# A change to a kernel

A Trainium2 kernel in raw Bass. Each change is traced through the code before it is run; then its result is given, and at the end why.

## The inputs

From the reference program:

~~~python
kernel_name = 'mk_conv_seq_d2_conv_nchw256_r4_748b8f'
~~~

The reference program's inputs, by name, type and shape:

~~~text
x: float32 [4, 64, 32, 32]
L0_conv_W_value: float32 [64, 64]
L0_conv_b_value: float32 [64]
L0_conv_W_off: float32 [64, 64]
L0_conv_b_off: float32 [64]
L0_conv_W_attn: float32 [64, 32]
L0_conv_b_attn: float32 [32]
L0_conv_W_out: float32 [64, 64]
L0_conv_b_out: float32 [64]
L1_conv_move0_bias: float32 [1, 64, 1, 1]
L1_conv_conv_w: float32 [64, 64, 3, 3]
L1_conv_bn_gamma: float32 [64]
L1_conv_bn_beta: float32 [64]
L1_conv_move1_bias: float32 [1, 64, 1, 1]
L1_conv_prelu_a: float32 [64]
L1_conv_move2_bias: float32 [1, 64, 1, 1]
~~~

## The kernel

This version passes the check below. Parts that the changes do not touch are left out, as marked.

~~~python
from contextlib import ExitStack
import numpy as np
import concourse.bass as bass
from concourse import mybir
F32 = mybir.dt.float32
BF16 = mybir.dt.bfloat16
I32 = mybir.dt.int32
ALU = mybir.AluOpType
ACT = mybir.ActivationFunctionType
AX = mybir.AxisListType
B, C, H, W = 4, 64, 32, 32
HEADS, POINTS = 8, 4
HD = C // HEADS
HP = HEADS * POINTS
NQ = H * W
PAIR = 2
G = B // PAIR
P = PAIR * C
YH = 2
RH = H // YH
HALF = RH * W
NCH = HALF // P
TAPS = 4
NT = TAPS * TAPS
TAP0 = -2
ROWS = YH * TAPS
SUMMED = range(ROWS - 1)
DVE_COLUMNS = [2] + [0] * (ROWS - 1)
GPSIMD_LINES = (0, 1)
ORDER = (1, 0, 2, 3)
HATS = [(yh, k) for yh in range(YH) for k in ORDER]
VP = H + TAPS
HW = W // 2
SEG = HW + TAPS - 1
CP = W + 2
K = 3
BN_EPS = 1e-5
# ... lines 38 to 41 left out
NPRM = p_pos + W
def constants():
# ... lines 44 to 56 left out
    rows = np.tile(np.concatenate(rows)[None], (P, 1))
    return np.concatenate([rows, sel.reshape(P, G * P), np.eye(P), avg, diff], 1).astype(np.float32)
def bf16_of(v):
    bits = np.asarray(v, np.float32).view(np.uint32)
    return (bits & np.uint32(0xFFFF0000)).view(np.float32)
def positions_in_parts():
    j = np.arange(W)
    left = (np.linspace(0.0, 1.0, W) * W - 0.5 - j - (j >= W // 2)).astype(np.float32)
    parts = np.zeros((P, W), np.float32)
    for n in range(3):
        parts[n] = bf16_of(left)
        left = left - parts[n]
    assert not left.any()
    return parts
# ... lines 71 to 73 left out
c_sel = c_mid + 2
c_eye = c_sel + G * P
c_avg = c_eye + P
c_dif = c_avg + P
NCONST = c_dif + P
def deformable_attention_then_binary_conv(nc, x, const, w_in, w_out, params, w_conv, w_abs, out):
    ctx = ExitStack()
    with ctx:
        def sb(name, shape, dt=F32):
            return ctx.enter_context(nc.sbuf_tensor(name, shape, dt))
        def sem(name):
            return ctx.enter_context(nc.semaphore(name))
        xs = sb("xs", [P, G, NQ])
        cst = sb("cst", [P, NCONST])
# ... lines 88 to 91 left out
        ones = sb("ones", [P, P])
# ... lines 93 to 97 left out
        wab = sb("wab", [P, K * K * C])
        wcb = sb("wcb", [P, K * K, C], BF16)
        vpad = sb("vpad", [P, G, VP, 2, SEG])
        u = sb("u", [P, 2, YH, HALF])
        tab = sb("tab", [P, 2, 2, HALF])
        hat = sb("hat", [P, YH, 2, TAPS, HALF])
        RY = 2
        ays = sb("ays", [P, RY, HALF])
        lsub = sb("lsub", [P, YH, HALF])
        ex = sb("ex", [P, YH, HALF])
        prob = sb("prob", [P, YH, HALF])
        lmax = sb("lmax", [P, YH, HALF // POINTS])
        lsum = sb("lsum", [P, YH, HALF // POINTS])
        lrec = sb("lrec", [P, YH, HALF // POINTS])
        RA, RAP = 3, 4
        a = sb("a", [P, RA, HALF])
        ap = sb("ap", [P, RAP, HALF])
        PR = 8
        prod = sb("prod", [P, PR, G, HALF])
        over_sum = sb("over", [P, 2 * YH])
        overt = sb("overt", [P, 2, HALF])
        overs = sb("overs", [P, 2, HALF])
        flag = sb("flag", [1, 2])
        flagi = sb("flagi", [1, 1], I32)
        x1 = sb("x1", [P, G, NQ])
        x1n = sb("x1n", [P, HALF])
# ... lines 124 to 129 left out
        def share(i, n, of=spare):
            return of[:, i * NQ:(i + n) * NQ]
# ... lines 132 to 135 left out
        gacc = hat[:].rearrange("p y d k n -> p (y d k n)")[:, 0:G * NQ].rearrange("p (g n) -> p g n", g=G)
        banks = [ctx.enter_context(nc.psum_tensor(f"banks{i}", [P, G, HALF], F32)) for i in range(4)]
        bank = [banks[i // 2][:, i % 2, :] for i in range(8)]
        ps_w = [banks[0], banks[1]]
        ps_out = [bank[4], bank[5]]
        ps_att = bank[6]
        ps_ay = bank[7]
        ps_y = [[bank[6], bank[7]], [bank[0], bank[1]]]
        ps_v = [[bank[0], bank[1]], [bank[5], bank[4]]]
        ps_off = [[bank[5], bank[4]], [bank[4], bank[5]]]
        ps_log = [bank[7], bank[4]]
        ps_flag = bank[6]
        ps_pair = bank[4]
        ps_gatt = [bank[0], bank[1]]
        ps_gw = [[bank[4], bank[5]], [bank[6], bank[7]]]
# ... lines 151 to 160 left out
        s_v = sem("values_ready")
        s_vp = sem("upper_values_stored")
        s_vlow = sem("lower_values_stored")
        s_pos = sem("position_parts_ready")
        s_u = sem("positions_ready")
        s_abs = sem("abs_ready")
        s_hat = sem("hats_ready")
# ... lines 168 to 171 left out
        s_rec = sem("recips_ready")
        s_prob = sem("probs_ready")
        s_att = sem("probs_turned")
        s_ay = sem("ay_ready")
        s_a = sem("tap_weights_ready")
        s_ayc = sem("ay_copied")
        s_ap = sem("gpsimd_tap_weights_ready")
        s_w = sem("spread_ready")
        s_p = sem("products_ready")
        s_s2 = [sem("even_pair_sums_ready"), sem("odd_pair_sums_ready")]
        s_acc = sem("units_projected")
        s_ov1 = sem("over_abs")
        s_ov = sem("over_ready")
        s_fps = sem("flag_summed")
        s_f1 = sem("flag_steps")
# ... lines 187 to 220 left out
        def chunk(t, g, yh):
            return t[:, g, yh * HALF:(yh + 1) * HALF]
        def chunk_of(images, g, yh):
            src = images[PAIR * g:PAIR * (g + 1)].rearrange("b c h w -> (b c) (h w)")
            return src[:, yh * HALF:(yh + 1) * HALF]
        def rows(ap):
            return ap.rearrange("p (y x) -> p y x", x=W)
        def along(ap, d):
            n = ap.shape[1]
            return ap.unsqueeze(1).to_broadcast([P, RH, n]) if d == 0 else ap.unsqueeze(2).to_broadcast([P, n, W])
        def grouped(ap):
            return ap.rearrange("p (n k) -> p n k", k=POINTS)
        def spread_points(ap):
            return ap.unsqueeze(2).to_broadcast([P, HALF // POINTS, POINTS])
        def sel_of(g):
            return cst[:, c_sel + g * P:c_sel + (g + 1) * P]
        def v_window(g, yh, ky, kx):
            y0 = yh * RH + ky + yh
            return vpad[:, g, y0:y0 + RH, :, kx:kx + HW].rearrange("p g y a x -> p g (y a) x")
        def values_of(g, yh):
            y0 = yh * RH - TAP0
            r = vpad[:, g, y0:y0 + RH, 0, -TAP0:]
            return bass.AP(r.tensor, r.offset, [r.ap[0], [2 * SEG, RH], [SEG + TAP0, 2], [1, HW + 1]])
        def both_halves(ap):
            r = rows(ap)
            return bass.AP(r.tensor, r.offset, [r.ap[0], [W, RH], [HW - 1, 2], [1, HW + 1]])
        def by_half_row(ap):
            return ap.rearrange("p g (n x) -> p g n x", x=HW)
        def tap_of(t):
            n, column = divmod(t, TAPS)
            yh, row = divmod(n, TAPS)
            return yh, ORDER[row], ORDER[column]
        def is_gpsimds(t):
            return t % TAPS >= DVE_COLUMNS[t // TAPS]
        def own_index(t):
            return sum(is_gpsimds(k) == is_gpsimds(t) for k in range(t))
        def taps_of(gpsimd):
            return [t for t in range(NT * YH) if is_gpsimds(t) == gpsimd]
        def weights_at(t):
            return ap[:, own_index(t) % RAP, :] if is_gpsimds(t) else a[:, own_index(t) % RA, :]
        def wait_for_hat(engine, yh, k):
            engine.wait_ge(s_hat, HATS.index((yh, k)) + 1)
        def products_done(t, g):
            return t + 1 + (g if t == NT * YH - 1 else 0)
        def units_of(n):
            first = TAPS * n
            if n == ROWS - 1:
                return [("tap", t) for t in range(first, first + TAPS)]
            return [("tap", first + 2), ("tap", first + 3), ("sum", n)]
        UNITS_AFTER = {6: [("tap", 2), ("tap", 3)], 7: [("sum", 0)], 17: [("tap", 15), ("sum", 3)], 18: [], 20: [],
                       21: [("tap", 18), ("tap", 19)], 31: [("tap", 28), ("tap", 29)]}
        for n in range(2, ROWS):
            for column in range(3):
                UNITS_AFTER.setdefault(TAPS * n + column, units_of(n - 1)[column:column + 1])
        UNITS = [unit for n in range(ROWS) for unit in units_of(n)]
        UPPER_UNITS = sum(len(units_of(n)) for n in range(TAPS))
        def units_done(unit, g=G - 1):
            at = UNITS.index(unit)
            return at + 1 + (g if at == len(UNITS) - 1 else 0)
        def final_chunk(n):
            yh, k = divmod(n, G)
            return yh, G - 1 - k
        def quadrant(i, g):
            return slice(i * C, (i + 1) * C), slice((i ^ g) * C, (i ^ g) * C + C)
        block = ctx.enter_context(nc.Block())
        @block.sync
        def _(sp):
            sp.dma_start(prm[:], params).then_inc(s_prm, 16)
            sp.dma_start(chunk(xs, 1, 0), chunk_of(x, 1, 0)).then_inc(s_x[0], 16)
            sp.dma_start(cst[:, 0:c_avg], const[:, 0:c_avg]).then_inc(s_cst, 16)
            for g in range(G):
                sp.dma_start(chunk(xs, g, 1), chunk_of(x, g, 1)).then_inc(s_x[1], 16)
            sp.dma_start(wo[:], w_out).then_inc(s_wo, 16)
            sp.dma_start(wcf[:], w_conv).then_inc(s_late, 16)
            sp.dma_start(wab[:], w_abs).then_inc(s_late, 16)
            sp.dma_start(cst[:, c_avg:], const[:, c_avg:]).then_inc(s_late, 16)
            for n in range(G * YH):
                yh, g = final_chunk(n)
                sp.wait_ge(s_res, n + 1)
                if g == 0:
                    sp.dma_start(chunk_of(out, g, yh), chunk(res, g, yh)).then_inc(s_done, 16)
                else:
                    for i in range(PAIR):
                        rows_in, rows_out = quadrant(i, g)
                        sp.dma_start(chunk_of(out, g, yh)[rows_in], chunk(res, g, yh)[rows_out]).then_inc(s_done, 16)
            sp.wait_ge(s_done, 16 * (1 + PAIR) * YH)
        @block.tensor
        def _(pe):
            def base_positions(yh, d):
                at = pos_b[:, 0:W] if d == 0 else pos_b[:, yh * RH:(yh + 1) * RH]
                pe.matmul(ps_off[yh][d][:], ones_b[:], along(at, d), start=True, stop=False, skip_group_check=True)
            def offsets(yh, d):
                for g in range(G):
                    mm = pe.matmul(ps_off[yh][d][g * C:(g + 1) * C, :], wp[:, d, :], chunk(xs, g, yh), start=False, stop=True,
                                   skip_group_check=True)
                mm.then_inc(s_off, 1)
            def logits_bias(yh):
                pe.matmul(ps_log[yh][:], top_ones[:], prm[:, p_att:p_att + HP].unsqueeze(1).to_broadcast([P, HALF // HP, HP]),
                          start=True, stop=False, skip_group_check=True)
            def logits(yh):
                for n in range(NCH):
                    for g in range(G):
                        at = n * P + g * C
                        q = yh * HALF + n * P
                        mm = pe.matmul(ps_log[yh][:, at:at + C], xs[:, g, q:q + P], wp[:, 2, :], start=False,
                                       stop=(n == NCH - 1 and g == G - 1), skip_group_check=True)
                mm.then_inc(s_log, 1)
            def values(yh):
                for g in range(G):
                    for i in range(PAIR):
                        rows_in, rows_out = quadrant(i, g)
                        mm = pe.matmul(ps_v[yh][g][rows_out], wv[rows_in, rows_in], chunk(xs, g, yh)[rows_in], start=True, stop=True)
                mm.then_inc(s_v, 1)
            def turn(yh):
                pe.wait_ge(s_prob, yh + 1)
                for n in range(NCH):
                    mm = pe.transpose(ps_att[:, n * P:(n + 1) * P], prob[:, yh, n * P:(n + 1) * P], cst[:, c_eye:c_eye + P])
                mm.then_inc(s_att, 1)
            def spread(t):
                pe.wait_ge(s_ap if is_gpsimds(t) else s_a, own_index(t) + 1)
                if t >= 2:
                    pe.wait_ge(s_p, products_done(t - 2, G - 1))
                for g in range(G):
                    rows_in = slice(g * C, (g + 1) * C)
                    for i in range(PAIR):
                        rows_out = slice(i * C, (i + 1) * C)
                        mm = pe.matmul(ps_w[t % 2][rows_out, g, :], sel_of(g)[rows_in, rows_out], weights_at(t)[rows_in],
                                       start=True, stop=True)
                mm.then_inc(s_w, 1)
            def carry_x(yh):
                if yh == 0:
                    pe.wait_ge(s_vlow, 2)
                else:
                    pe.wait_ge(s_x1, 2)
                for g in range(G):
                    for i in range(PAIR):
                        rows_of_i = slice(i * C, (i + 1) * C)
                        mm = pe.matmul(ps_out[g][rows_of_i], cst[rows_of_i, c_eye + i * C:c_eye + (i + 1) * C],
                                       chunk(xs, g, yh)[rows_of_i], start=True, stop=False, skip_group_check=True)
                mm.then_inc(s_carry, 1)
            def project_image(source, g, last):
                for i in range(PAIR):
                    rows_in, rows_out = quadrant(i, g)
                    mm = pe.matmul(ps_out[g][rows_out], wo[rows_in, rows_in], source[rows_in, g, :], start=False, stop=last,
                                   skip_group_check=True)
                return mm
            def project(unit):
                kind, n = unit
                if unit == UNITS[0]:
                    pe.wait_ge(s_wo, 16)
                    pe.wait_ge(s_carry, 1)
                if unit == UNITS[UPPER_UNITS]:
                    pe.wait_ge(s_carry, 2)
                last = unit in (UNITS[UPPER_UNITS - 1], UNITS[-1])
                if kind == "sum":
                    pe.wait_ge(s_s2[n % 2], 16 * (n // 2 + 1))
                    source = prod[:, TAPS * n % PR]
                else:
                    pe.wait_ge(s_p, products_done(n, 0))
                    source = prod[:, n % PR]
                mm = project_image(source, 0, last)
                if unit == UNITS[-1]:
                    mm.then_inc(s_acc, 1)
                    pe.wait_ge(s_p, products_done(n, 1))
                project_image(source, 1, last).then_inc(s_acc, 1)
            def convolve_row(yh, ky, first_row, last_row):
                for kx in range(K):
                    y0 = yh * RH + first_row + ky
                    for g in range(G):
                        for i in range(PAIR):
                            rows_in, rows_out = quadrant(i, g)
                            mm = pe.matmul(ps_y[yh][g][rows_out, first_row * W:last_row * W], wcb[rows_in, ky * K + kx, :],
                                           sg[rows_in, g, y0:y0 + last_row - first_row, kx:kx + W], start=(ky == 0 and kx == 0),
                                           stop=(ky == K - 1 and kx == K - 1 and last_row == RH), skip_group_check=True)
                return mm
            def convolve_above(ky):
                convolve_row(0, ky, 0, RH if ky < K - 1 else RH - 1)
            def convolve_rest():
                convolve_row(0, 2, RH - 1, RH).then_inc(s_y, 1)
                for ky in range(K):
                    mm = convolve_row(1, ky, 0, RH)
                mm.then_inc(s_y, 1)
# ... lines 403 to 423 left out
            turn(0)
            base_positions(1, 1)
            offsets(1, 1)
            for t in range(NT * YH):
                spread(t)
                if t == 1:
                    pe.wait_ge(s_sub, 2)
                    base_positions(1, 0)
# ... lines 432 to 434 left out
                    values(1)
                if t == TAPS + 1:
                    carry_x(0)
                if t == NT + 4:
                    carry_x(1)
                for unit in UNITS_AFTER.get(t, []):
                    project(unit)
                if t == 2 * TAPS + 1:
                    pe.wait_ge(s_ay, TAPS)
                    turn(1)
                if t == 28:
                    pe.wait_ge(s_ov, 4)
                    pe.wait_ge(s_ay, ROWS)
                    pe.matmul(ps_flag[0:1, 0:4], ones[:, 0:1], over_sum[:], start=True, stop=True).then_inc(s_fps, 1)
            project(UNITS[-2])
            pe.wait_ge(s_f1, 1)
            pe.wait_ge(s_wc, 1)
            pe.wait_ge(s_sg, 2)
            pe.wait_ge(s_zero, 3)
# ... lines 454 to 493 left out
        def _(act):
            act.dma_start(win[:], w_in).then_inc(s_win, 16)
            act.dma_start(chunk(xs, 0, 0), chunk_of(x, 0, 0)).then_inc(s_x[0], 16)
            def positions(yh, d, count):
                act.wait_ge(s_off, count)
                nc.scalar.activation(u[:, d, yh, :], ps_off[yh][d][:], ACT.Identity, bias=prm[:, p_off + d:p_off + d + 1]).then_inc(s_u, 1)
            def distances(n):
                yh, k = HATS[n]
                act.wait_ge(s_u, 2 * yh + 2)
                if n >= 2:
                    act.wait_ge(s_hat, n - 1)
                nc.scalar.activation(tab[:, n % 2], u[:, :, yh, :], ACT.Abs, bias=cst[:, c_tap + k:c_tap + k + 1]).then_inc(s_abs, 1)
            def hats(n):
                yh, k = HATS[n]
                act.wait_ge(s_abs, n + 1)
                nc.scalar.activation(hat[:, yh, :, k, :], tab[:, n % 2], ACT.Relu, bias=1.0, scale=-1.0).then_inc(s_hat, 1)
            def copy_ay(n):
                act.wait_ge(s_ay, n + 1)
                if n == 0:
                    act.wait_ge(s_a, DVE_COLUMNS[0])
                if n >= RY:
                    act.wait_ge(s_ap, sum(TAPS - c for c in DVE_COLUMNS[:n - RY + 1]))
                nc.scalar.activation(ays[:, n % RY, :], ps_ay[:], ACT.Identity).then_inc(s_ayc, 1)
            def over(n):
                yh, d = divmod(n, 2)
                if n >= 2:
                    act.wait_ge(s_ov, n - 1)
                nc.scalar.activation(overt[:, n % 2, :], u[:, d, yh, :], ACT.Abs, bias=cst[:, c_mid:c_mid + 1]).then_inc(s_ov1, 1)
                act.wait_ge(s_ov1, n + 1)
                nc.scalar.activation(overs[:, n % 2, :], overt[:, n % 2, :], ACT.Relu, bias=cst[:, c_mid + 1:c_mid + 2],
                                     accum_out=over_sum[:, n:n + 1]).then_inc(s_ov, 1)
            act.wait_ge(s_sub, 1)
            nc.scalar.activation(ex[:, 0, :], lsub[:, 0, :], ACT.Exp).then_inc(s_exp, 1)
# ... lines 527 to 532 left out
            distances(1)
            distances(2)
            hats(1)
            distances(3)
            hats(2)
            copy_ay(0)
            hats(3)
            copy_ay(1)
            positions(1, 1, 3)
            positions(1, 0, 4)
            act.wait_ge(s_sub, 2)
# ... lines 544 to 546 left out
            for g in range(G):
                nc.scalar.activation(values_of(g, 1), both_halves(ps_v[1][g][:]), ACT.Identity,
                                     bias=prm[:, p_bv:p_bv + 1]).then_inc(s_vlow, 1)
            copy_ay(2)
            distances(4)
            hats(4)
            distances(5)
            distances(6)
            hats(5)
            copy_ay(3)
            distances(7)
            hats(6)
            hats(7)
            copy_ay(4)
            for n in range(2 * YH):
                over(n)
            copy_ay(5)
            nc.scalar.activation(st[:, 16:17], prm[:, p_bo:p_bo + 1], ACT.Identity, bias=prm[:, p_move0:p_move0 + 1]).then_inc(s_mo, 1)
            act.wait_ge(s_acc, UPPER_UNITS)
            nc.scalar.activation(x1n[:], ps_out[1][:], ACT.Identity, bias=prm[:, p_bo:p_bo + 1]).then_inc(s_x1, 1)
            nc.scalar.activation(chunk(x1, 0, 0), ps_out[0][:], ACT.Identity, bias=prm[:, p_bo:p_bo + 1]).then_inc(s_x1, 1)
            act.wait_ge(s_zero, 3)
            def sign(g, yh, of, bias, done):
                nc.scalar.activation(sg[:, g, 1 + yh * RH:1 + (yh + 1) * RH, 1:1 + W], rows(of), ACT.Sign, bias=bias).then_inc(done, 1)
            act.wait_ge(s_x1, 2)
            sign(1, 0, x1n[:], prm[:, p_move0:p_move0 + 1], s_sg)
            sign(0, 0, chunk(x1, 0, 0), prm[:, p_move0:p_move0 + 1], s_sg)
            for i in range(PAIR):
                rows_in, rows_out = quadrant(i, 1)
                nc.scalar.activation(chunk(x1, 1, 0)[rows_out], x1n[rows_in], ACT.Identity).then_inc(s_x1swap, 1)
            copy_ay(6)
            act.wait_ge(s_late, 48)
            nc.scalar.activation(wcb[:], wcf[:].rearrange("p (k c) -> p k c", k=K * K), ACT.Sign).then_inc(s_wc, 1)
            nc.scalar.activation(wabs[:], wab[:], ACT.Abs, accum_out=st[:, 0:1]).then_inc(s_wab, 1)
            copy_ay(7)
            act.wait_ge(s_wab, 1)
            nc.scalar.activation(st[:, 1:2], st[:, 0:1], ACT.Identity, scale=1.0 / (K * K * C)).then_inc(s_pre, 1)
            nc.scalar.activation(st[:, 4:5], prm[:, p_beta:p_beta + 1], ACT.Identity, bias=prm[:, p_move1:p_move1 + 1]).then_inc(s_pre, 1)
            nc.scalar.activation(st[:, 5:6], prm[:, p_prelu:p_prelu + 1], ACT.Identity, scale=-1.0, bias=1.0).then_inc(s_pre, 1)
            act.wait_ge(s_pre, 1)
            nc.scalar.activation(st[:, 2:3], st[:, 1:2], ACT.Identity, scale=st[:, 1:2]).then_inc(s_pre, 1)
            nc.scalar.activation(st[:, 3:4], prm[:, p_gamma:p_gamma + 1], ACT.Identity, scale=st[:, 1:2]).then_inc(s_pre, 1)
            act.wait_ge(s_mo, 1)
            for g in range(G):
                act.wait_ge(s_acc, units_done(UNITS[-1], g))
                sign(g, 1, ps_out[g][:], st[:, 16:17], s_sg)
            for i in range(PAIR):
# ... lines 594 to 623 left out
        def _(pool):
            pool.memset(ones[:], 1.0).then_inc(s_zero, 1)
            pool.memset(vpad[:].rearrange("p g y a x -> p (g y a x)"), 0.0).then_inc(s_zero, 1)
            pool.memset(sg[:].rearrange("p g y x -> p (g y x)"), 0.0).then_inc(s_zero, 1)
            def weight(t):
                yh, ky, kx = tap_of(t)
                j = own_index(t)
                pool.wait_ge(s_ayc, t // TAPS + 1)
                wait_for_hat(pool, yh, kx)
                if j >= RAP:
                    pool.wait_ge(s_w, taps_of(True)[j - RAP] + 1)
                pool.tensor_tensor(ap[:, j % RAP, :], ays[:, t // TAPS % RY, :], hat[:, yh, 0, kx, :], ALU.mult).then_inc(s_ap, 1)
            def pair_sum(n):
                t = TAPS * n
                pool.wait_ge(s_p, products_done(t + 1, G - 1))
                pool.dma_start(prod[:, t % PR], prod[:, (t + 1) % PR], accum_op=ALU.add).then_inc(s_s2[n % 2], 16)
            weight(2)
            weight(3)
            for n in range(ROWS - 1):
                for column in range(TAPS):
                    weight(TAPS * (n + 1) + column)
                    if column == 1:
                        pair_sum(n)
                if n == 0:
                    pool.wait_ge(s_rec, 2)
                    pool.tensor_tensor(grouped(prob[:, 1, :]), grouped(ex[:, 1, :]), spread_points(lrec[:, 1, :]),
                                       ALU.mult).then_inc(s_prob, 1)
            pool.wait_ge(s_shift, 3)
            for n in GPSIMD_LINES:
                yh, g = final_chunk(n)
                pool.wait_ge(s_z, n + 1)
                pool.tensor_scalar(chunk(zq, g, yh), chunk(zz, g, yh), prm[:, p_prelu:p_prelu + 1], st[:, 13:14], ALU.mult,
                                   ALU.add).then_inc(s_l, 1)
        @block.vector
        def _(dve):
            def softmax_max(yh):
                dve.wait_ge(s_log, yh + 1)
                nc.vector.tensor_reduce(lmax[:, yh, :], grouped(ps_log[yh][:]), AX.X, ALU.max).then_inc(s_max, 1)
            def softmax_sub(yh):
                dve.wait_ge(s_max, yh + 1)
                nc.vector.tensor_tensor(grouped(lsub[:, yh, :]), grouped(ps_log[yh][:]), spread_points(lmax[:, yh, :]),
                                        ALU.subtract).then_inc(s_sub, 1)
            def softmax_sum(yh):
                dve.wait_ge(s_exp, yh + 1)
                nc.vector.tensor_reduce(lsum[:, yh, :], grouped(ex[:, yh, :]), AX.X, ALU.add).then_inc(s_sum, 1)
            def softmax_recip(yh):
                dve.wait_ge(s_sum, yh + 1)
                nc.vector.reciprocal(lrec[:, yh, :], lsum[:, yh, :]).then_inc(s_rec, 1)
            def softmax_scale():
                dve.wait_ge(s_rec, 1)
                nc.vector.tensor_tensor(grouped(prob[:, 0, :]), grouped(ex[:, 0, :]), spread_points(lrec[:, 0, :]),
                                        ALU.mult).then_inc(s_prob, 1)
            def store_upper_values():
                dve.wait_ge(s_zero, 2)
                dve.wait_ge(s_v, 1)
                for g in range(G):
                    nc.vector.tensor_scalar(values_of(g, 0), both_halves(ps_v[0][g][:]), prm[:, p_bv:p_bv + 1], None,
                                            ALU.add).then_inc(s_vp, 1)
            def attend(n):
                yh, row = divmod(n, TAPS)
                dve.wait_ge(s_att, yh + 1)
                if n:
                    dve.wait_ge(s_ayc, n)
                wait_for_hat(dve, yh, ORDER[row])
                nc.vector.tensor_tensor(ps_ay[:], ps_att[:], hat[:, yh, 1, ORDER[row], :], ALU.mult).then_inc(s_ay, 1)
            def weight(t):
                yh, ky, kx = tap_of(t)
                i = own_index(t)
                dve.wait_ge(s_ay, t // TAPS + 1)
                wait_for_hat(dve, yh, kx)
                if i >= RA:
                    dve.wait_ge(s_w, taps_of(False)[i - RA] + 1)
                nc.vector.tensor_tensor(a[:, i % RA, :], ps_ay[:], hat[:, yh, 0, kx, :], ALU.mult).then_inc(s_a, 1)
            def product(t):
                yh, ky, kx = tap_of(t)
                if yh == 0 and ky == TAPS - 1:
                    dve.wait_ge(s_vlow, 2)
                if t >= PR:
                    old = t - PR
                    if old // TAPS in SUMMED and old % TAPS < 2:
                        n = old // TAPS
                        if old % TAPS == 0:
                            dve.wait_ge(s_acc, units_done(("sum", n)))
                        else:
                            dve.wait_ge(s_s2[n % 2], 16 * (n // 2 + 1))
                    else:
                        dve.wait_ge(s_acc, units_done(("tap", old)))
                dve.wait_ge(s_w, t + 1)
                both = slice(0, G)
                for g in ([both] if t < NT * YH - 1 else [slice(g, g + 1) for g in range(G)]):
                    nc.vector.tensor_tensor(by_half_row(prod[:, t % PR, g, :]), by_half_row(ps_w[t % 2][:, g, :]),
                                            v_window(g, yh, ky, kx), ALU.mult).then_inc(s_p, 1)
            def residual_of(yh, g, of, done):
                nc.vector.scalar_tensor_tensor(out=chunk(gacc, g, yh), in0=of[:], scalar=prm[:, p_bo:p_bo + 1],
                                               in1=chunk(xs, g, yh), op0=ALU.add, op1=ALU.add).then_inc(done, 1)
            nc.vector.memset(top_ones[:], 0.0).then_inc(s_top, 1)
            dve.wait_ge(s_top, 1)
# ... lines 721 to 734 left out
            ROW_AFTER = [1, 3, 6, 10, 14, 18, 22]
            for t in range(NT * YH):
# ... lines 737 to 743 left out
                if t in ROW_AFTER:
                    n = ROW_AFTER.index(t) + 1
                    attend(n)
                if t == NT * YH - 2:
                    dve.wait_ge(s_fps, 1)
                    nc.vector.reduce_sum(flag[:, 0:1], ps_flag[0:1, 0:4], AX.X).then_inc(s_f1, 1)
            dve.wait_ge(s_f1, 1)
            nc.vector.tensor_scalar(flagi[:], flag[:, 0:1], 0.0, None, ALU.is_gt).then_inc(s_flag, 1)
            dve.wait_ge(s_sg, G + 1)
            nc.vector.tensor_scalar(chunk(x1, 0, 1), ps_out[0][:], prm[:, p_bo:p_bo + 1], None, ALU.add).then_inc(s_x1low, 1)
            dve.wait_ge(s_flag, 1)
            beyond = dve.value_load(flagi[0:1, 0:1], min_val=0, max_val=1)
            with dve.If(beyond > 0):
                dve.wait_ge(s_gt, 1)
                for yh in range(YH):
                    nc.vector.tensor_copy(gatt[:, yh * HALF:(yh + 1) * HALF], ps_gatt[yh][:]).then_inc(s_gd, 1)
                    for d in range(2):
                        at = cst[:, c_abs:c_abs + W] if d == 0 else cst[:, c_abs + yh * RH:c_abs + (yh + 1) * RH]
# ... lines 762 to 764 left out
                def general_hat(axis, key, times, into, base, done):
                    dve.wait_ge(s_gd, base)
                    nc.vector.tensor_scalar(gt[:, 0, :], gxy[:, axis, :], cst[:, bass.ds(c_neg + key, 1)], 1.0, ALU.add,
                                            ALU.add).then_inc(s_gd, 1)
                    dve.wait_ge(s_gd, base + 1)
                    nc.vector.tensor_scalar(gt[:, 1, :], gt[:, 0, :], -1.0, 2.0, ALU.mult, ALU.add).then_inc(s_gd, 1)
                    dve.wait_ge(s_gd, base + 2)
                    nc.vector.tensor_tensor(gt[:, 0, :], gt[:, 0, :], gt[:, 1, :], ALU.min).then_inc(s_gd, 1)
                    dve.wait_ge(s_gd, base + 3)
                    nc.vector.scalar_tensor_tensor(out=into, in0=gt[:, 0, :], scalar=0.0, in1=times, op0=ALU.max,
                                                   op1=ALU.mult).then_inc(done, 1)
                SETUP, PER_Y, PER_X = 7, 4, 3 + G * YH
# ... lines 777 to 832 left out
            def scaled(n):
                yh, g = final_chunk(n)
                if n == 0:
                    dve.wait_ge(s_k, 1)
                    dve.wait_ge(s_x1low, 1)
                    dve.wait_ge(s_x1swap, 4)
                nc.vector.scalar_tensor_tensor(out=chunk(zz, g, yh), in0=ps_y[yh][g][:], scalar=st[:, 10:11], in1=chunk(x1, g, yh),
                                               op0=ALU.mult, op1=ALU.add).then_inc(s_z, 1)
            def prelu(n):
                yh, g = final_chunk(n)
                dve.wait_ge(s_r, n + 1)
                if n in GPSIMD_LINES:
                    dve.wait_ge(s_l, GPSIMD_LINES.index(n) + 1)
                else:
                    dve.wait_ge(s_q, n + 1 - len(GPSIMD_LINES))
                nc.vector.scalar_tensor_tensor(out=chunk(res, g, yh), in0=chunk(zr, g, yh), scalar=st[:, 5:6], in1=chunk(zq, g, yh),
                                               op0=ALU.mult, op1=ALU.add).then_inc(s_res, 1)
# ... lines 850 to 857 left out
def kernel(**inputs):
    import concourse.bacc as _bacc
    from concourse.bass_utils import run_bass_kernel_spmd as _run
    def get(name):
        return np.ascontiguousarray(inputs[name])
    def blocks(w):
        out = np.zeros((P, w.shape[1] * PAIR), w.dtype)
        for i in range(PAIR):
            out[i * w.shape[0]:(i + 1) * w.shape[0], i * w.shape[1]:(i + 1) * w.shape[1]] = w
        return out
# ... lines 868 to 872 left out
    arrays = {
# ... lines 874 to 877 left out
        "params": np.concatenate([np.tile(np.stack(params, 1), (PAIR, 1)), np.tile(get("L0_conv_b_off").reshape(HP, 2), (B, 1)),
                                  np.tile(get("L0_conv_b_attn").reshape(1, HP), (P, 1)), positions_in_parts()], 1),
        "w_conv": np.tile(conv_w.transpose(1, 2, 3, 0).reshape(C, K * K * C), (PAIR, 1)),
        "w_abs": np.tile(conv_w.reshape(C, C * K * K), (PAIR, 1)),
# ... lines 882 to 884 left out
    args = [nc.dram_tensor(n, v.shape, F32, kind="ExternalInput").ap() for n, v in arrays.items()]
    args.append(nc.dram_tensor("out_dram", (B, C, H, W), F32, kind="ExternalOutput").ap())
# ... lines 887 to 890 left out
~~~

## The check

Each version is built for the chip and then run in the instruction-level simulator with its race detector on. The run must end, and the outputs must be finite and agree with the reference within bounds. A version can fail by a data race, a semaphore race, a deadlock, NaN or inf, wrong values, a read of memory that it has not written, or a refusal by the build. The simulator fills memory that was never written with NaN and refuses most reads of bytes that still belong to an earlier tile.

## Change 1, to the kernel above

~~~diff
--- before.py
+++ after.py
@@ -24,7 +24,10 @@
 NT = TAPS * TAPS
 TAP0 = -2
 ROWS = YH * TAPS
-SUMMED = range(ROWS - 1)
+SUMMED = range(ROWS - 2)
+SPREADS = [(0,), (1,)] + [(t, t + 1) for t in range(2, ROWS * TAPS - 2, 2)] + [(ROWS * TAPS - 2,), (ROWS * TAPS - 1,)]
+SWAPPED = [pair[1] for pair in SPREADS if len(pair) == 2]
+TURN_AFTER = 9
 DVE_COLUMNS = [2] + [0] * (ROWS - 1)
 GPSIMD_LINES = (0, 1)
 ORDER = (1, 0, 2, 3)
@@ -98,11 +101,13 @@
         wab = sb("wab", [P, K * K * C])
         wcb = sb("wcb", [P, K * K, C], BF16)
         vpad = sb("vpad", [P, G, VP, 2, SEG])
+        vswap = sb("vswap", [P, G, VP, 2, SEG])
         u = sb("u", [P, 2, YH, HALF])
         tab = sb("tab", [P, 2, 2, HALF])
         hat = sb("hat", [P, YH, 2, TAPS, HALF])
-        RY = 2
+        RY = 3
         ays = sb("ays", [P, RY, HALF])
+        att = sb("att", [P, YH, HALF])
         lsub = sb("lsub", [P, YH, HALF])
         ex = sb("ex", [P, YH, HALF])
         prob = sb("prob", [P, YH, HALF])
@@ -112,12 +117,12 @@
         RA, RAP = 3, 4
         a = sb("a", [P, RA, HALF])
         ap = sb("ap", [P, RAP, HALF])
-        PR = 8
+        PR = 12
         prod = sb("prod", [P, PR, G, HALF])
         over_sum = sb("over", [P, 2 * YH])
         overt = sb("overt", [P, 2, HALF])
         overs = sb("overs", [P, 2, HALF])
-        flag = sb("flag", [1, 2])
+        flag = sb("flag", [1, 8])
         flagi = sb("flagi", [1, 1], I32)
         x1 = sb("x1", [P, G, NQ])
         x1n = sb("x1n", [P, HALF])
@@ -136,15 +141,16 @@
         gacc = hat[:].rearrange("p y d k n -> p (y d k n)")[:, 0:G * NQ].rearrange("p (g n) -> p g n", g=G)
         banks = [ctx.enter_context(nc.psum_tensor(f"banks{i}", [P, G, HALF], F32)) for i in range(4)]
         bank = [banks[i // 2][:, i % 2, :] for i in range(8)]
-        ps_w = [banks[0], banks[1]]
+        ps_w = [banks[0], banks[1], banks[3]]
+        NW = len(ps_w)
         ps_out = [bank[4], bank[5]]
-        ps_att = bank[6]
-        ps_ay = bank[7]
+        turn_slot = (TURN_AFTER + 1) % NW
+        ps_att = [bank[6], ps_w[turn_slot][:, 0, :]]
         ps_y = [[bank[6], bank[7]], [bank[0], bank[1]]]
         ps_v = [[bank[0], bank[1]], [bank[5], bank[4]]]
         ps_off = [[bank[5], bank[4]], [bank[4], bank[5]]]
         ps_log = [bank[7], bank[4]]
-        ps_flag = bank[6]
+        ps_flag = bank[4]
         ps_pair = bank[4]
         ps_gatt = [bank[0], bank[1]]
         ps_gw = [[bank[4], bank[5]], [bank[6], bank[7]]]
@@ -161,6 +167,7 @@
         s_v = sem("values_ready")
         s_vp = sem("upper_values_stored")
         s_vlow = sem("lower_values_stored")
+        s_vswap = [sem("swapped_upper_values_in"), sem("swapped_lower_values_in")]
         s_pos = sem("position_parts_ready")
         s_u = sem("positions_ready")
         s_abs = sem("abs_ready")
@@ -172,9 +179,9 @@
         s_rec = sem("recips_ready")
         s_prob = sem("probs_ready")
         s_att = sem("probs_turned")
+        s_attc = sem("turned_probs_copied")
         s_ay = sem("ay_ready")
         s_a = sem("tap_weights_ready")
-        s_ayc = sem("ay_copied")
         s_ap = sem("gpsimd_tap_weights_ready")
         s_w = sem("spread_ready")
         s_p = sem("products_ready")
@@ -234,9 +241,10 @@
             return ap.unsqueeze(2).to_broadcast([P, HALF // POINTS, POINTS])
         def sel_of(g):
             return cst[:, c_sel + g * P:c_sel + (g + 1) * P]
-        def v_window(g, yh, ky, kx):
+        def v_window(t, g):
+            yh, ky, kx = tap_of(t)
             y0 = yh * RH + ky + yh
-            return vpad[:, g, y0:y0 + RH, :, kx:kx + HW].rearrange("p g y a x -> p g (y a) x")
+            return (vswap if t in SWAPPED else vpad)[:, g, y0:y0 + RH, :, kx:kx + HW].rearrange("p g y a x -> p g (y a) x")
         def values_of(g, yh):
             y0 = yh * RH - TAP0
             r = vpad[:, g, y0:y0 + RH, 0, -TAP0:]
@@ -262,26 +270,29 @@
             engine.wait_ge(s_hat, HATS.index((yh, k)) + 1)
         def products_done(t, g):
             return t + 1 + (g if t == NT * YH - 1 else 0)
-        def units_of(n):
-            first = TAPS * n
-            if n == ROWS - 1:
-                return [("tap", t) for t in range(first, first + TAPS)]
-            return [("tap", first + 2), ("tap", first + 3), ("sum", n)]
-        UNITS_AFTER = {6: [("tap", 2), ("tap", 3)], 7: [("sum", 0)], 17: [("tap", 15), ("sum", 3)], 18: [], 20: [],
-                       21: [("tap", 18), ("tap", 19)], 31: [("tap", 28), ("tap", 29)]}
-        for n in range(2, ROWS):
-            for column in range(3):
-                UNITS_AFTER.setdefault(TAPS * n + column, units_of(n - 1)[column:column + 1])
-        UNITS = [unit for n in range(ROWS) for unit in units_of(n)]
-        UPPER_UNITS = sum(len(units_of(n)) for n in range(TAPS))
+        def is_swapped(unit):
+            return unit[0] == "tap" and unit[1] in SWAPPED
+        def last_read(t):
+            row, column = divmod(t, TAPS)
+            if row in SUMMED and column == 0:
+                return ("sum", row)
+            return ("tap", t)
+        UNITS_AFTER = {7: [("tap", 3)], 9: [("tap", 1), ("sum", 0)], 11: [("tap", 5), ("tap", 7)], 13: [("sum", 1)],
+                       15: [("tap", 9), ("tap", 11)], 17: [("sum", 2)], 19: [("tap", 13), ("tap", 15)], 21: [("sum", 3)],
+                       25: [("sum", 4)], 27: [("tap", 17), ("tap", 19), ("tap", 21)], 29: [("sum", 5), ("tap", 24)],
+                       30: [("tap", 23), ("tap", 25)], 31: [("tap", 27)]}
+        UNITS_AT_END = [("tap", 29), ("tap", 26), ("tap", 28), ("tap", 30), ("tap", 31)]
+        UNITS = [unit for t in sorted(UNITS_AFTER) for unit in UNITS_AFTER[t]] + UNITS_AT_END
+        UPPER_UNITS = UNITS.index(("sum", 3)) + 1
         def units_done(unit, g=G - 1):
             at = UNITS.index(unit)
             return at + 1 + (g if at == len(UNITS) - 1 else 0)
         def final_chunk(n):
             yh, k = divmod(n, G)
             return yh, G - 1 - k
-        def quadrant(i, g):
-            return slice(i * C, (i + 1) * C), slice((i ^ g) * C, (i ^ g) * C + C)
+        def quadrant(i, g, swapped=False):
+            j = i ^ g ^ swapped
+            return slice(i * C, (i + 1) * C), slice(j * C, (j + 1) * C)
         block = ctx.enter_context(nc.Block())
         @block.sync
         def _(sp):
@@ -294,6 +305,12 @@
             sp.dma_start(wcf[:], w_conv).then_inc(s_late, 16)
             sp.dma_start(wab[:], w_abs).then_inc(s_late, 16)
             sp.dma_start(cst[:, c_avg:], const[:, c_avg:]).then_inc(s_late, 16)
+            for yh in range(YH):
+                sp.wait_ge([s_vp, s_vlow][yh], 2)
+                at = slice(yh * VP // YH, (yh + 1) * VP // YH)
+                for i in range(PAIR):
+                    rows_in, rows_out = quadrant(i, 1)
+                    sp.dma_start(vswap[rows_out, :, at], vpad[rows_in, :, at]).then_inc(s_vswap[yh], 16)
             for n in range(G * YH):
                 yh, g = final_chunk(n)
                 sp.wait_ge(s_res, n + 1)
@@ -334,17 +351,21 @@
             def turn(yh):
                 pe.wait_ge(s_prob, yh + 1)
                 for n in range(NCH):
-                    mm = pe.transpose(ps_att[:, n * P:(n + 1) * P], prob[:, yh, n * P:(n + 1) * P], cst[:, c_eye:c_eye + P])
+                    mm = pe.transpose(ps_att[yh][:, n * P:(n + 1) * P], prob[:, yh, n * P:(n + 1) * P], cst[:, c_eye:c_eye + P])
                 mm.then_inc(s_att, 1)
             def spread(t):
                 pe.wait_ge(s_ap if is_gpsimds(t) else s_a, own_index(t) + 1)
-                if t >= 2:
-                    pe.wait_ge(s_p, products_done(t - 2, G - 1))
+                if t == 2:
+                    pe.wait_ge(s_attc, 1)
+                if t == TURN_AFTER + 1:
+                    pe.wait_ge(s_attc, 2)
+                if t >= NW:
+                    pe.wait_ge(s_p, products_done(t - NW, G - 1))
                 for g in range(G):
-                    rows_in = slice(g * C, (g + 1) * C)
                     for i in range(PAIR):
-                        rows_out = slice(i * C, (i + 1) * C)
-                        mm = pe.matmul(ps_w[t % 2][rows_out, g, :], sel_of(g)[rows_in, rows_out], weights_at(t)[rows_in],
+                        rows_in = slice(g * C + i * HP, g * C + (i + 1) * HP)
+                        lhs = cst[rows_in, c_sel + g * P + (i ^ g) * C:c_sel + g * P + (i ^ g) * C + C]
+                        mm = pe.matmul(ps_w[t % NW][quadrant(i, g, t in SWAPPED)[1], g, :], lhs, weights_at(t)[rows_in],
                                        start=True, stop=True)
                 mm.then_inc(s_w, 1)
             def carry_x(yh):
@@ -352,15 +373,19 @@
                     pe.wait_ge(s_vlow, 2)
                 else:
                     pe.wait_ge(s_x1, 2)
-                for g in range(G):
+                    pe.wait_ge(s_ov, 4)
+                    pe.matmul(ps_flag[0:1, 0:4], ones[:, 0:1], over_sum[:], start=True, stop=True).then_inc(s_fps, 1)
+                for g in reversed(range(G)):
+                    if yh and g == 0:
+                        pe.wait_ge(s_f1, 1)
                     for i in range(PAIR):
                         rows_of_i = slice(i * C, (i + 1) * C)
                         mm = pe.matmul(ps_out[g][rows_of_i], cst[rows_of_i, c_eye + i * C:c_eye + (i + 1) * C],
                                        chunk(xs, g, yh)[rows_of_i], start=True, stop=False, skip_group_check=True)
                 mm.then_inc(s_carry, 1)
-            def project_image(source, g, last):
+            def project_image(source, swapped, g, last):
                 for i in range(PAIR):
-                    rows_in, rows_out = quadrant(i, g)
+                    rows_in, rows_out = quadrant(i, g, swapped)
                     mm = pe.matmul(ps_out[g][rows_out], wo[rows_in, rows_in], source[rows_in, g, :], start=False, stop=last,
                                    skip_group_check=True)
                 return mm
@@ -378,11 +403,15 @@
                 else:
                     pe.wait_ge(s_p, products_done(n, 0))
                     source = prod[:, n % PR]
-                mm = project_image(source, 0, last)
+                swapped = is_swapped(unit)
+                at = UNITS.index(unit)
+                if at and is_swapped(UNITS[at - 1]) != swapped:
+                    pe.wait_ge(s_acc, at)
+                mm = project_image(source, swapped, 0, last)
                 if unit == UNITS[-1]:
                     mm.then_inc(s_acc, 1)
                     pe.wait_ge(s_p, products_done(n, 1))
-                project_image(source, 1, last).then_inc(s_acc, 1)
+                project_image(source, swapped, 1, last).then_inc(s_acc, 1)
             def convolve_row(yh, ky, first_row, last_row):
                 for kx in range(K):
                     y0 = yh * RH + first_row + ky
@@ -424,8 +453,9 @@
             turn(0)
             base_positions(1, 1)
             offsets(1, 1)
-            for t in range(NT * YH):
-                spread(t)
+            for taps in SPREADS:
+                for t in taps:
+                    spread(t)
                 if t == 1:
                     pe.wait_ge(s_sub, 2)
                     base_positions(1, 0)
@@ -435,19 +465,16 @@
                     values(1)
                 if t == TAPS + 1:
                     carry_x(0)
-                if t == NT + 4:
+                if t == TURN_AFTER:
+                    pe.wait_ge(s_p, products_done(t + 1 - NW, G - 1))
+                    turn(1)
+                if t == NT + 7:
                     carry_x(1)
                 for unit in UNITS_AFTER.get(t, []):
                     project(unit)
-                if t == 2 * TAPS + 1:
-                    pe.wait_ge(s_ay, TAPS)
-                    turn(1)
-                if t == 28:
-                    pe.wait_ge(s_ov, 4)
-                    pe.wait_ge(s_ay, ROWS)
-                    pe.matmul(ps_flag[0:1, 0:4], ones[:, 0:1], over_sum[:], start=True, stop=True).then_inc(s_fps, 1)
-            project(UNITS[-2])
-            pe.wait_ge(s_f1, 1)
+            for unit in UNITS_AT_END[:-1]:
+                project(unit)
+            pe.wait_ge(s_p, products_done(NT * YH - 3, G - 1))
             pe.wait_ge(s_wc, 1)
             pe.wait_ge(s_sg, 2)
             pe.wait_ge(s_zero, 3)
@@ -507,13 +534,11 @@
                 yh, k = HATS[n]
                 act.wait_ge(s_abs, n + 1)
                 nc.scalar.activation(hat[:, yh, :, k, :], tab[:, n % 2], ACT.Relu, bias=1.0, scale=-1.0).then_inc(s_hat, 1)
-            def copy_ay(n):
-                act.wait_ge(s_ay, n + 1)
-                if n == 0:
-                    act.wait_ge(s_a, DVE_COLUMNS[0])
-                if n >= RY:
-                    act.wait_ge(s_ap, sum(TAPS - c for c in DVE_COLUMNS[:n - RY + 1]))
-                nc.scalar.activation(ays[:, n % RY, :], ps_ay[:], ACT.Identity).then_inc(s_ayc, 1)
+            def copy_turned(yh):
+                act.wait_ge(s_att, yh + 1)
+                if yh == 0:
+                    act.wait_ge(s_ay, 1)
+                nc.scalar.activation(att[:, yh, :], ps_att[yh][:], ACT.Identity).then_inc(s_attc, 1)
             def over(n):
                 yh, d = divmod(n, 2)
                 if n >= 2:
@@ -533,11 +558,10 @@
             distances(1)
             distances(2)
             hats(1)
+            copy_turned(0)
             distances(3)
             hats(2)
-            copy_ay(0)
             hats(3)
-            copy_ay(1)
             positions(1, 1, 3)
             positions(1, 0, 4)
             act.wait_ge(s_sub, 2)
@@ -547,24 +571,23 @@
             for g in range(G):
                 nc.scalar.activation(values_of(g, 1), both_halves(ps_v[1][g][:]), ACT.Identity,
                                      bias=prm[:, p_bv:p_bv + 1]).then_inc(s_vlow, 1)
-            copy_ay(2)
             distances(4)
             hats(4)
+            copy_turned(1)
             distances(5)
             distances(6)
             hats(5)
-            copy_ay(3)
             distances(7)
             hats(6)
             hats(7)
-            copy_ay(4)
             for n in range(2 * YH):
                 over(n)
-            copy_ay(5)
             nc.scalar.activation(st[:, 16:17], prm[:, p_bo:p_bo + 1], ACT.Identity, bias=prm[:, p_move0:p_move0 + 1]).then_inc(s_mo, 1)
             act.wait_ge(s_acc, UPPER_UNITS)
             nc.scalar.activation(x1n[:], ps_out[1][:], ACT.Identity, bias=prm[:, p_bo:p_bo + 1]).then_inc(s_x1, 1)
             nc.scalar.activation(chunk(x1, 0, 0), ps_out[0][:], ACT.Identity, bias=prm[:, p_bo:p_bo + 1]).then_inc(s_x1, 1)
+            act.wait_ge(s_fps, 1)
+            nc.scalar.activation(flag[:, 4:8], ps_flag[0:1, 0:4], ACT.Identity, accum_out=flag[:, 0:1]).then_inc(s_f1, 1)
             act.wait_ge(s_zero, 3)
             def sign(g, yh, of, bias, done):
                 nc.scalar.activation(sg[:, g, 1 + yh * RH:1 + (yh + 1) * RH, 1:1 + W], rows(of), ACT.Sign, bias=bias).then_inc(done, 1)
@@ -574,11 +597,9 @@
             for i in range(PAIR):
                 rows_in, rows_out = quadrant(i, 1)
                 nc.scalar.activation(chunk(x1, 1, 0)[rows_out], x1n[rows_in], ACT.Identity).then_inc(s_x1swap, 1)
-            copy_ay(6)
             act.wait_ge(s_late, 48)
             nc.scalar.activation(wcb[:], wcf[:].rearrange("p (k c) -> p k c", k=K * K), ACT.Sign).then_inc(s_wc, 1)
             nc.scalar.activation(wabs[:], wab[:], ACT.Abs, accum_out=st[:, 0:1]).then_inc(s_wab, 1)
-            copy_ay(7)
             act.wait_ge(s_wab, 1)
             nc.scalar.activation(st[:, 1:2], st[:, 0:1], ACT.Identity, scale=1.0 / (K * K * C)).then_inc(s_pre, 1)
             nc.scalar.activation(st[:, 4:5], prm[:, p_beta:p_beta + 1], ACT.Identity, bias=prm[:, p_move1:p_move1 + 1]).then_inc(s_pre, 1)
@@ -628,21 +649,21 @@
             def weight(t):
                 yh, ky, kx = tap_of(t)
                 j = own_index(t)
-                pool.wait_ge(s_ayc, t // TAPS + 1)
+                pool.wait_ge(s_ay, t // TAPS + 1)
                 wait_for_hat(pool, yh, kx)
                 if j >= RAP:
                     pool.wait_ge(s_w, taps_of(True)[j - RAP] + 1)
                 pool.tensor_tensor(ap[:, j % RAP, :], ays[:, t // TAPS % RY, :], hat[:, yh, 0, kx, :], ALU.mult).then_inc(s_ap, 1)
             def pair_sum(n):
                 t = TAPS * n
-                pool.wait_ge(s_p, products_done(t + 1, G - 1))
-                pool.dma_start(prod[:, t % PR], prod[:, (t + 1) % PR], accum_op=ALU.add).then_inc(s_s2[n % 2], 16)
+                pool.wait_ge(s_p, products_done(t + 2, G - 1))
+                pool.dma_start(prod[:, t % PR], prod[:, (t + 2) % PR], accum_op=ALU.add).then_inc(s_s2[n % 2], 16)
             weight(2)
             weight(3)
             for n in range(ROWS - 1):
                 for column in range(TAPS):
                     weight(TAPS * (n + 1) + column)
-                    if column == 1:
+                    if column == 2 and n in SUMMED:
                         pair_sum(n)
                 if n == 0:
                     pool.wait_ge(s_rec, 2)
@@ -681,11 +702,16 @@
                                             ALU.add).then_inc(s_vp, 1)
             def attend(n):
                 yh, row = divmod(n, TAPS)
-                dve.wait_ge(s_att, yh + 1)
                 if n:
-                    dve.wait_ge(s_ayc, n)
+                    dve.wait_ge(s_attc, yh + 1)
+                    source = att[:, yh, :]
+                else:
+                    dve.wait_ge(s_att, 1)
+                    source = ps_att[0][:]
+                if n >= RY:
+                    dve.wait_ge(s_ap, sum(TAPS - c for c in DVE_COLUMNS[:n - RY + 1]))
                 wait_for_hat(dve, yh, ORDER[row])
-                nc.vector.tensor_tensor(ps_ay[:], ps_att[:], hat[:, yh, 1, ORDER[row], :], ALU.mult).then_inc(s_ay, 1)
+                nc.vector.tensor_tensor(ays[:, n % RY, :], source, hat[:, yh, 1, ORDER[row], :], ALU.mult).then_inc(s_ay, 1)
             def weight(t):
                 yh, ky, kx = tap_of(t)
                 i = own_index(t)
@@ -693,26 +719,27 @@
                 wait_for_hat(dve, yh, kx)
                 if i >= RA:
                     dve.wait_ge(s_w, taps_of(False)[i - RA] + 1)
-                nc.vector.tensor_tensor(a[:, i % RA, :], ps_ay[:], hat[:, yh, 0, kx, :], ALU.mult).then_inc(s_a, 1)
+                nc.vector.tensor_tensor(a[:, i % RA, :], ays[:, t // TAPS % RY, :], hat[:, yh, 0, kx, :], ALU.mult).then_inc(s_a, 1)
             def product(t):
                 yh, ky, kx = tap_of(t)
                 if yh == 0 and ky == TAPS - 1:
                     dve.wait_ge(s_vlow, 2)
+                if t in SWAPPED:
+                    dve.wait_ge(s_vswap[0], 16 * PAIR)
+                    if yh or ky == TAPS - 1:
+                        dve.wait_ge(s_vswap[1], 16 * PAIR)
                 if t >= PR:
                     old = t - PR
-                    if old // TAPS in SUMMED and old % TAPS < 2:
-                        n = old // TAPS
-                        if old % TAPS == 0:
-                            dve.wait_ge(s_acc, units_done(("sum", n)))
-                        else:
-                            dve.wait_ge(s_s2[n % 2], 16 * (n // 2 + 1))
+                    row, column = divmod(old, TAPS)
+                    if row in SUMMED and column == 2:
+                        dve.wait_ge(s_s2[row % 2], 16 * (row // 2 + 1))
                     else:
-                        dve.wait_ge(s_acc, units_done(("tap", old)))
+                        dve.wait_ge(s_acc, units_done(last_read(old)))
                 dve.wait_ge(s_w, t + 1)
                 both = slice(0, G)
                 for g in ([both] if t < NT * YH - 1 else [slice(g, g + 1) for g in range(G)]):
-                    nc.vector.tensor_tensor(by_half_row(prod[:, t % PR, g, :]), by_half_row(ps_w[t % 2][:, g, :]),
-                                            v_window(g, yh, ky, kx), ALU.mult).then_inc(s_p, 1)
+                    nc.vector.tensor_tensor(by_half_row(prod[:, t % PR, g, :]), by_half_row(ps_w[t % NW][:, g, :]),
+                                            v_window(t, g), ALU.mult).then_inc(s_p, 1)
             def residual_of(yh, g, of, done):
                 nc.vector.scalar_tensor_tensor(out=chunk(gacc, g, yh), in0=of[:], scalar=prm[:, p_bo:p_bo + 1],
                                                in1=chunk(xs, g, yh), op0=ALU.add, op1=ALU.add).then_inc(done, 1)
@@ -744,9 +771,6 @@
                 if t in ROW_AFTER:
                     n = ROW_AFTER.index(t) + 1
                     attend(n)
-                if t == NT * YH - 2:
-                    dve.wait_ge(s_fps, 1)
-                    nc.vector.reduce_sum(flag[:, 0:1], ps_flag[0:1, 0:4], AX.X).then_inc(s_f1, 1)
             dve.wait_ge(s_f1, 1)
             nc.vector.tensor_scalar(flagi[:], flag[:, 0:1], 0.0, None, ALU.is_gt).then_inc(s_flag, 1)
             dve.wait_ge(s_sg, G + 1)
~~~

### Trace

1. Hunks in order.
- Constants: SUMMED becomes rows 0-5; SPREADS, SWAPPED and TURN_AFTER=9 are new.
- SBUF: vswap and att are new, RY goes 2 to 3, PR 8 to 12, flag to [1,8].
- PSUM: ps_w gains banks[3], ps_att becomes two places, ps_ay goes, ps_flag moves to bank4.
- Semaphores: s_vswap[2] and s_attc are new, s_ayc goes.
- Helpers: v_window, last_read, UNITS tables, quadrant(swapped).
- SP: four DMAs from vpad to vswap.
- PE: turn, spread with K=32, carry_x with the flag matmul, project with an s_acc wait, the main loop.
- ACT: copy_turned, flag sum; copy_ay goes.
- Pool: s_ay waits, pair_sum takes t and t+2.
- DVE: attend writes ays, product waits change, reduce_sum goes.

2. Tables. SPREADS is (0),(1),(2,3)...(28,29),(30),(31), so SWAPPED is 3,5,...,29. After each group t is 0,1,3,5,...,29,30,31. The tests t==5, 9 and 23 and all UNITS_AFTER keys (7...31) are among these. UNITS holds sums 0-5, every odd tap, and 24,26,28,30: 26 units. Sums cover 4n and 4n+2 for n=0..5, so every tap enters once. UPPER_UNITS is 12, with exactly taps 0-15 before it. The test guarding values(1) is partly left out; whether its t is odd cannot be seen.

3. Do the halves still match? Logits put image i of group g at columns g*64+i*32, so after the turn those are its partitions. `values` stores it in half i^g. The new spread reads rows g*64+i*32 and selector columns (i^g)*64, the same block, with the other 32 rows belonging to the other image. Swapped, the output goes to half i^g^1. The DMA uses quadrant(i,1), exchanging the halves of vpad. project with rows_in i writes i^g^1, which is the natural image half. Values agree, given that the partly left out selector is zero across images.

4. vswap coverage. VP=36: slices 0:18 and 18:36 are both copied fully. Upper values fill rows 2-17, lower 18-33, the rest is the Pool memset. SP waits s_vp 2, and DVE waited s_zero 2 before that. Windows with yh=0, ky at most 2 end at row 17; ky=3 ends at 18, and yh=1 starts at 17. `if yh or ky == TAPS - 1: dve.wait_ge(s_vswap[1], 16 * PAIR)` covers those. Each wait is for the full 32 of two DMAs, so no partial count passes.

5. PSUM slot banks[3]. ps_att[0] is bank6 and ps_log[0] bank7. spread(2) waits s_attc 1; ACT's copy waits s_att 1 and s_ay 1, so attend(0) has finished reading too, and the logits were read before s_prob 1. For turn(1), turn_slot=10%3=1, bank2. The slot's last product is 7, and `pe.wait_ge(s_p, products_done(t + 1 - NW, G - 1))` is s_p 8. spread(10) waits s_attc 2. At the end, slot 2 is last used by t=29 and ps_y[0] lies there; the wait is s_p 30. ps_y[1] lies in slot 0, last used by t=30, and project(tap 30) waits s_p 31 first.

6. Row tiles. Could two TensorE writes from different row tiles meet in one bank and quadrant? The Trainium skill's PSUM page gives an error for that and reports different quadrants clean between two engines; its AWS quote is stricter, forbidding different row tiles in one bank at once. Within spread, i=0 and i=1 use rows g*64 and g*64+32 into different halves of bank g, as project already does with rows 0 and 64. Tap t+1 is in another slot. Reuse after three taps passes through s_p. In project, changing pairing waits `pe.wait_ge(s_acc, at)`, exactly the number of earlier units. carry to project passes s_carry. Starts 0/32/64/96 are legal for spread's 32-row operands.

7. Flag in bank4. carry_x(1) waits s_x1 2, so ACT has read both ps_out. The flag matmul gives s_fps; ACT, after its s_x1 increments, waits s_fps and writes flag[0:1] by accum_out, then s_f1. Bank5 is carried meanwhile, and bank4 only after s_f1 1. ACT's over calls precede its s_acc wait, so s_ov 4 comes. DVE waits s_f1 before reading flag. No cycle: s_acc 12 needs key 21, before 23.

8. prod ring against PE order. spread(k) needs product(k-3), so product(t) may wait on units with key at most t+2. t=12 needs sum0 (9); 13 tap1 (9); 16 sum1 (13); 20 sum2 (17); 24 sum3 (21); 28 sum4 (25); 29 tap17 (27); 31 tap19 (27). Columns 2 (14,18,22,26,30) wait s_s2 16,16,32,32,48. All hold. Units at key 29 need products 22 and 24; key 31 needs 27; the end needs 29 first, whose slot waits only on tap17.

9. Can two pair sums on one semaphore overlap? With PR=12, product(4n+12) is the one that waits for sum n, but pair_sum(n+2) waits only product(4n+10). The old chain is gone. PE program order replaces it: sum0 is at key 9, before spread(10); sum1 at 13 before spread(14); sum2 at 17 before 18; sum3 at 21 before 22. project(sum n) waits s_s2, so product(4n+10) follows the full sum n. That closes the semaphore question.

10. ays ring. attend(3) writes slot 0 after s_ap 2 (taps 2,3); attend(4) waits 6; attend(7) waits 18, row 4's end. DVE's own weights 0 and 1 were consumed by spreads before product(1). Pool weight waits s_ay row+1. attend(4) after product 10 waits s_attc 2, given after key 9. ACT's copy_turned(1) follows hats(4), which needs only earlier positions.

11. Pool progress. weight(t) waits s_w t-3; pair_sum(n) follows weight(4n+6) and waits product(4n+2). That product needs at most pair_sum(n-3). prob(1) comes after weight(7), as before, and turn(1) after spread(9), which needs weights 8 and 9, is later. No cycle.

12. Space. Growth is vswap 10944, att 4096, ays 2048, prod 16384, about 33 KB per partition. Listed buffers come to roughly 200 KB against about 208 KiB; a few small ones are left out, so the total cannot be formed. Operands: attend writes SBUF with at most one PSUM input; the accumulate DMA stays on Pool. Left-out code may still name s_ayc, ps_ay or the old v_window; nothing printed does.

13. Weighing: the riskiest new access is the reuse of s_s2 with PR=12, closed by the placement of sums in UNITS_AFTER ahead of spread(4n+10). Next is ps_w[2] over ps_att[0], closed by `pe.wait_ge(s_attc, 1)`. Remaining doubts are space and the unseen guard of values(1). The forecast is a pass.

Verdict before the run: it passes the check (chance of passing: 77 in 100).

### Result

The version passed the check. It also gave the right result on a Trainium2 chip.

## Why change 1 passed

A near version failed with a semaphore race:

~~~text
SemaphoreRace: SP (I-65) increments semaphore 113:swapped_values_in from 32 to 48 and is not ordered after DVE (I-994)'s wait for it >= 32, which can be met by SP (I-62) (incremented it to 16), SP (I-63) (incremented it to 32) and also by SP (I-63) (incremented it to 32) and this update: on hardware the wait may pass after either.
~~~

From that version to this one:

~~~diff
--- before.py
+++ after.py
@@ -168,5 +168,5 @@
         s_vp = sem("upper_values_stored")
         s_vlow = sem("lower_values_stored")
-        s_vswap = sem("swapped_values_in")
+        s_vswap = [sem("swapped_upper_values_in"), sem("swapped_lower_values_in")]
         s_pos = sem("position_parts_ready")
         s_u = sem("positions_ready")
@@ -271,4 +271,6 @@
         def products_done(t, g):
             return t + 1 + (g if t == NT * YH - 1 else 0)
+        def is_swapped(unit):
+            return unit[0] == "tap" and unit[1] in SWAPPED
         def last_read(t):
             row, column = divmod(t, TAPS)
@@ -309,5 +311,5 @@
                 for i in range(PAIR):
                     rows_in, rows_out = quadrant(i, 1)
-                    sp.dma_start(vswap[rows_out, :, at], vpad[rows_in, :, at]).then_inc(s_vswap, 16)
+                    sp.dma_start(vswap[rows_out, :, at], vpad[rows_in, :, at]).then_inc(s_vswap[yh], 16)
             for n in range(G * YH):
                 yh, g = final_chunk(n)
@@ -402,5 +404,8 @@
                     pe.wait_ge(s_p, products_done(n, 0))
                     source = prod[:, n % PR]
-                swapped = kind == "tap" and n in SWAPPED
+                swapped = is_swapped(unit)
+                at = UNITS.index(unit)
+                if at and is_swapped(UNITS[at - 1]) != swapped:
+                    pe.wait_ge(s_acc, at)
                 mm = project_image(source, swapped, 0, last)
                 if unit == UNITS[-1]:
@@ -721,5 +726,7 @@
                     dve.wait_ge(s_vlow, 2)
                 if t in SWAPPED:
-                    dve.wait_ge(s_vswap, 16 * PAIR * (1 if yh == 0 and ky < TAPS - 1 else YH))
+                    dve.wait_ge(s_vswap[0], 16 * PAIR)
+                    if yh or ky == TAPS - 1:
+                        dve.wait_ge(s_vswap[1], 16 * PAIR)
                 if t >= PR:
                     old = t - PR
~~~

The place most easily broken is the half-by-half copy into `vswap`. SP starts two DMAs per half of the rows. Between the halves it waits only for `[s_vp, s_vlow][yh]`, never for its own earlier copies.

In the near version all four raised one semaphore, and DVE waited on it for 32 before an upper-row swapped product. The message says SP I-65's increment from 32 to 48 is not ordered after DVE I-994's wait for >= 32, and lists that increment among those that can meet the wait. The DMA page gives the reason: a DMA's 16 increments come from engines that finish independently, so a later DMA's early ones can fill the count while an upper copy is still landing.

Here `.then_inc(s_vswap[yh], 16)` gives each half its own semaphore. Exactly two DMAs raise each, and `dve.wait_ge(s_vswap[0], 16 * PAIR)` asks for all 32, so only both upper copies can satisfy it. `if yh or ky == TAPS - 1:` adds the second semaphore for windows that reach row 18 or beyond.

The same edit adds `pe.wait_ge(s_acc, at)` where the pairing of halves changes between units. It keeps two row tiles from writing one bank and quadrant together. The near version's message says nothing of that wait, so what the lack of that wait alone does is not shown here.

The trace in hindsight. Step 4 decided the point the near version shows: two DMAs per semaphore, a wait for the full 32, and rows 17 and 18 as the border between halves. Step 6 closed the row-tile risk with `pe.wait_ge(s_acc, at)`. Step 9 closed `s_s2`: the sums sit at keys 9, 13, 17 and 21, ahead of spreads 10, 14, 18 and 22.

One clause of step 11 is false. It says that product(4n+2) needs at most pair_sum(n-3), but spread(4n+2) follows `project` of sum n-2 on PE, as step 9 itself says, so it needs pair_sum(n-2). That sum is still earlier than pair_sum(n), so the conclusion of no cycle stands. Step 13 ranked `s_s2` as the riskiest access and left `s_vswap` unranked.

Steps 2, 3 and 12 rested partly on left-out lines: the guard of `values(1)`, the selector's zeros across images, and the space total with possible leftover names. The result settles these for this version. The chip run gave the right result with the K=32 spread whose two row tiles write different quadrants of one bank.

To carry over. When a change adds DMAs that load a buffer in parts and a consumer waits for one part, check that each DMA of a later part that raises the semaphore of that wait is ordered after the wait or after the increments that the wait counts.
